# A change to a kernel

A Trainium2 kernel in raw Bass. Each change is traced through the code before it is run; then its result is given, and at the end why.

## The inputs

From the reference program:

~~~python
kernel_name = 'mk_flamingo_gated_d1_seqx_r8_45d129'
~~~

The reference program's inputs, by name, type and shape:

~~~text
x: float32 [2, 256, 256]
ctx_512: float32 [2, 512, 64]
g_xattn: float32 [1]
g_ffn: float32 [1]
L0_xattn_Wq: float32 [2048, 256]
L0_xattn_w_kc_q: float32 [16, 128, 192]
L0_xattn_w_kc_kv: float32 [16, 128, 64]
L0_xattn_W_qr: float32 [16, 192, 64]
L0_xattn_W_kr: float32 [16, 64, 64]
L0_xattn_Wo: float32 [256, 2048]
L0_ffn_gate_w: float32 [64, 256]
L0_ffn_gu_w: float32 [64, 128, 256]
L0_ffn_dp_w: float32 [64, 256, 64]
L0_ffn_sh_gate_w: float32 [64, 256]
L0_ffn_sh_up_w: float32 [64, 256]
L0_ffn_sh_down_w: float32 [256, 64]
L0_ffn_sh_gate1_w: float32 [1, 256]
~~~

## The kernel

This version passes the check below. Parts that the changes do not touch are left out, as marked.

~~~python
from contextlib import ExitStack
import concourse.bass as bass
from concourse import mybir
from concourse.alu_op_type import AluOpType as ALU
F32 = mybir.dt.float32
F32R = mybir.dt.float32r
ACT = mybir.ActivationFunctionType
AX = mybir.AxisListType.X
P = 128
B, S, DIM = 2, 256, 256
L, DC = 512, 64
H, HK, CQ, R = 16, 128, 192, 64
E, EI, TOPK = 64, 64, 8
LN_EPS = 1e-5
TOK = B * S
NT = TOK // P
NC = DIM // P
NS = S // P
NL = L // P
HP = H // 2
QH = CQ // 2
TILES = B * 2 * NS
EP = E // 2
NP = EP + 1
# ... lines 25 to 27 left out
GU = NC * 2 * P
FW = GU + DIM
RING = 4
CI, CC, CS, CZ = 0, P, P + NL * DC, P + 2 * NL * DC
CONSTS = CZ + E
def gated_cross_attention_moe(nc, x, ctx, consts, gains, w_fold_r, w_fold_a, w_fold_b, gate_w, shared_gate1, w_experts, out):
    with ExitStack() as stack:
        def sb(name, shape, dt=F32):
            return stack.enter_context(nc.sbuf_tensor(name, shape, dt))
        def sem(name):
            return stack.enter_context(nc.semaphore(name))
        bank = [stack.enter_context(nc.psum_tensor(f"bank{i}", [P, 512], F32)) for i in range(8)]
        x_sb = sb("x_sb", [P, NT, DIM])
        ctx_sb = sb("ctx_sb", [P, B, NL, DC])
        con = sb("con", [P, CONSTS])
        gain_raw = sb("gain_raw", [P, 2])
        gain = sb("gain", [P, 2])
        eps = sb("eps", [P, 1])
        gate_raw = sb("gate_raw", [P, NC, E])
        gate_hl = sb("gate_hl", [P, NC, 2, E], F32R)
        g1_raw = sb("g1_raw", [P, NC, P])
        g1_hi = sb("g1_hi", [P, NC, P], F32R)
        g1_lo = sb("g1_lo", [P, NC, P], F32R)
        stats = sb("stats", [P, NT, 6])
        meanvar = sb("meanvar", [P, NT, 2])
        stdev = sb("stdev", [P, NT])
        rstd = sb("rstd", [P, NT])
        normed = sb("normed", [P, NT, DIM])
        nT_hi = sb("nT_hi", [P, NC, TOK], F32R)
        nT_lo = sb("nT_lo", [P, NC, TOK], F32R)
        kv = sb("kv", [P, B * NL, 2, DC])
        rot = sb("rot", [P, B * NL, DC])
        K_hi = sb("K_hi", [P, B, L], F32R)
        K_lo = sb("K_lo", [P, B, L], F32R)
        raw_r = sb("raw_r", [QH, W1COLS])
        raw_a = sb("raw_a", [P, W2COLS])
        raw_b = sb("raw_b", [P, W3COLS])
        rT = sb("rT", [P, HK])
        foldF = sb("foldF", [P, 2, DC])
        A_hi = sb("A_hi", [P, NC, P], F32R)
        A_lo = sb("A_lo", [P, NC, P], F32R)
        Bout = sb("Bout", [P, HP, DIM])
        Q = [sb(f"Q{h}", [P, TOK], F32R) for h in range(2)]
        nmax = sb("nmax", [P, TILES])
        rsum = sb("rsum", [P, TILES])
        rinv = sb("rinv", [P, TILES])
        prob = [sb(f"prob{i}", [P, L]) for i in range(4)]
        probT = [[sb(f"probT{b}{h}", [P, NL, S]) for h in range(2)] for b in range(B)]
        ctxT = sb("ctxT", [P, HP, TOK])
        x1 = sb("x1", [P, NT, DIM])
# ... lines 78 to 98 left out
        outT = sb("outT", [P, NC, TOK])
        fin = sb("fin", [P, NT, DIM])
        ident = con[:, CI:CI + P]
        cos = con[:, CC:CC + NL * DC].rearrange("p (l d) -> p l d", l=NL)
        sin = con[:, CS:CS + NL * DC].rearrange("p (l d) -> p l d", l=NL)
        stacked = con[:, CZ:CZ + E]
        names = """x_loaded ctx_loaded con_loaded raw_r_loaded raw_a_loaded raw_b_loaded small_loaded out_stored
            eps_set stat1 mv1 sd1 rstd1 norm1 xT1 xhi1 xlo1
            rope_cos rope_sin rope_done kT_made k_hi k_lo
            rT_made rT_copied F_made F_copied A_made A_hi_made A_lo_made B_made B_copied
            q_made q_hi q_lo scored max_made exp_made inv_made normalised transposed probT_copied
            attended ctx_copied gain_made gain_done
            out_made x1_made stat2 mv2 sd2 rstd2 norm2 xT2 xhi2 xlo2
            gate_hi gate_lo g1_split g1_rest logits_made logits_copied top_made cut_made shift_made chosen_made expl_made
            picked_made sum_made pinv_made route_made routeT_made routeT_hi routeT_lo
            w_hi w_lo pick_made gate_mm up_mm weight_mm silu_made shared_g_made gu_made weighted_made in_hi_made
            in_ready down_mm outT_copied outT_t fin_made""".split()
        s = {n: sem(n) for n in names}
        ffn_loaded = [sem(f"ffn_loaded{i}") for i in range(RING)]
        block = stack.enter_context(nc.Block())
        wr_r = w_fold_r.rearrange("t p n -> p t n")
        wa_r = w_fold_a.rearrange("t p n -> p t n")
        wb_r = w_fold_b.rearrange("t p n -> p t n")
        wf_r = w_experts.rearrange("t p n -> p t n")
        def tile_of(i):
            return i // (2 * NS), i // NS % 2, i % NS
        def dyn(ap3, t):
            return ap3[:, bass.ds(t, 1), :].rearrange("p a n -> p (a n)")
        @block.sync
        def _(sp):
            def load_r(t):
                sp.dma_start(raw_r[:, :], dyn(wr_r, t)).then_inc(s["raw_r_loaded"], 16)
            def load_a(t):
                sp.dma_start(raw_a[:, :], dyn(wa_r, t)).then_inc(s["raw_a_loaded"], 16)
            def load_b(t):
                sp.dma_start(raw_b[:, :], dyn(wb_r, t)).then_inc(s["raw_b_loaded"], 16)
            sp.dma_start(x_sb[:, :, :], x).then_inc(s["x_loaded"], 16)
            load_r(0)
            load_a(0)
            sp.dma_start(con[:, :], consts).then_inc(s["con_loaded"], 16)
            sp.dma_start(ctx_sb[:, :, :, :], ctx).then_inc(s["ctx_loaded"], 16)
            load_b(0)
            sp.dma_start(gain_raw[:, :], gains).then_inc(s["small_loaded"], 16)
            sp.dma_start(gate_raw[:, :, :], gate_w).then_inc(s["small_loaded"], 16)
            sp.dma_start(g1_raw[:, :, :], shared_gate1).then_inc(s["small_loaded"], 16)
            for q in range(RING):
                sp.dma_start(ffn_raw[q][:, :], dyn(wf_r, q)).then_inc(ffn_loaded[q], 16)
            with sp.Fori(1, HP) as t:
                sp.wait_ge(s["rT_made"], t)
                load_r(t)
                sp.wait_ge(s["A_made"], t)
                load_a(t)
                sp.wait_ge(s["B_made"], t)
                load_b(t)
            with sp.Fori(0, (NP - 1 - RING) // RING) as u:
                for j in range(RING):
                    sp.wait_ge(s["w_lo"], u * RING + j + 1)
                    sp.dma_start(ffn_raw[j][:, :], dyn(wf_r, u * RING + j + RING)).then_inc(ffn_loaded[j], 16)
            for q in range(NP - 1 - (NP - 1) % RING, NP):
                sp.wait_ge(s["w_lo"], q - RING + 1)
                sp.dma_start(ffn_raw[q % RING][:, :], wf_r[:, q, :]).then_inc(ffn_loaded[q % RING], 16)
            for tt in range(NT):
                sp.wait_ge(s["fin_made"], tt + 1)
                sp.dma_start(out[:, tt, :], fin[:, tt, :]).then_inc(s["out_stored"], 16)
            sp.wait_ge(s["out_stored"], 16 * NT)
        @block.gpsimd
        def _(pool):
            def split_lo(slot, q):
                pool.wait_ge(s["w_hi"], q + 1)
                nc.gpsimd.tensor_tensor(ffn_lo[slot][:, :], ffn_raw[slot][:, :], ffn_hi[slot][:, :].bitcast(F32),
                                        ALU.subtract).then_inc(s["w_lo"], 1)
            pool.wait_ge(s["small_loaded"], 48)
            pool.wait_ge(s["gate_hi"], 1)
            nc.gpsimd.tensor_tensor(gate_hl[:, :, 1, :], gate_raw[:, :, :], gate_hl[:, :, 0, :].bitcast(F32),
                                    ALU.subtract).then_inc(s["gate_lo"], 1)
            pool.wait_ge(s["g1_split"], 1)
            nc.gpsimd.tensor_tensor(g1_lo[:, :, :], g1_raw[:, :, :], g1_hi[:, :, :].bitcast(F32),
                                    ALU.subtract).then_inc(s["g1_rest"], 1)
            for q in range(2):
                split_lo(q, q)
            with pool.Fori(0, (NP - 1) // RING - 1) as u:
                for j in range(RING):
                    split_lo((2 + j) % RING, u * RING + j + 2)
            for q in range(NP - 1 - RING + 2, NP):
                split_lo(q % RING, q)
        @block.scalar
        def _(act):
            def copy(dst, src, done):
                nc.scalar.activation(dst, src, ACT.Copy).then_inc(s[done], 1)
            act.wait_ge(s["mv1"], NT)
            nc.scalar.activation(stdev[:, :], meanvar[:, :, 1], ACT.Sqrt, bias=eps[:, 0:1]).then_inc(s["sd1"], 1)
            act.preload_act_table(ACT.Exp)
            def fold_hi(t):
                act.wait_ge(s["A_made"], t + 1)
                copy(A_hi[:, :, :], bank[6][:, 0:NC * P].rearrange("p (c n) -> p c n", c=NC), "A_hi_made")
            def split_nT_hi(tt, b, made, done):
                act.wait_ge(s[made], tt + 1)
                copy(nT_hi[:, :, tt * P:(tt + 1) * P], bank[b][:, 0:NC * P].rearrange("p (c n) -> p c n", c=NC), done)
            for b in range(B):
                act.wait_ge(s["kT_made"], b + 1)
                copy(K_hi[:, b, :], bank[b][:, :], "k_hi")
            for tt in range(NT):
                split_nT_hi(tt, 2 + tt % 2, "xT1", "xhi1")
            fold_hi(0)
            def q_hi(t, h):
                act.wait_ge(s["q_made"], t + 1)
                copy(Q[h][0:DC, :], bank[5][DC * h:DC * h + DC, :], "q_hi")
            for h in range(2):
                q_hi(0, h)
            act.wait_ge(s["small_loaded"], 48)
            copy(gate_hl[:, :, 0, :], gate_raw[:, :, :], "gate_hi")
            copy(g1_hi[:, :, :], g1_raw[:, :, :], "g1_split")
            nc.scalar.activation(gain[:, :], gain_raw[:, :], ACT.Tanh).then_inc(s["gain_done"], 1)
            def exponentials(t, i):
                act.wait_ge(s["max_made"], t * TILES + i + 1)
                nc.scalar.activation(prob[i % 4][:, :], bank[i % 2][:, :], ACT.Exp, bias=nmax[:, i:i + 1],
                                     accum_out=rsum[:, i:i + 1]).then_inc(s["exp_made"], 1)
            def copy_probT(t, i):
                b, h, sc = tile_of(i)
                act.wait_ge(s["transposed"], t * TILES + i + 1)
                copy(probT[b][h][:, :, sc * P:(sc + 1) * P], bank[2 + i % 2][:, :].rearrange("p (l n) -> p l n", l=NL),
                     "probT_copied")
            def copy_ctx(t, b):
                act.wait_ge(s["attended"], t * B + b + 1)
                copy(dyn(ctxT[:, :, b * S:(b + 1) * S], t), bank[4][:, 0:S], "ctx_copied")
            def pair(t, first, last):
                for i in range(TILES):
                    if i == 0 and not first:
                        q_hi(t, 1)
                    if i == 6 and not last:
                        q_hi(t + 1, 0)
                    exponentials(t, i)
                    if i >= 2:
                        copy_probT(t, i - 2)
                    elif not first:
                        copy_probT(t - 1, TILES + i - 2)
                    if not first and i in (1, 5):
                        copy_ctx(t - 1, i // 4)
                    if not last:
                        if i == 3:
                            fold_hi(t + 1)
            pair(0, True, False)
            with act.Fori(1, HP - 1) as t:
                pair(t, False, False)
            pair(HP - 1, False, True)
            copy_probT(HP - 1, TILES - 2)
            copy_probT(HP - 1, TILES - 1)
            copy_ctx(HP - 1, 0)
            copy_ctx(HP - 1, 1)
            def weights_hi(slot, q):
                act.wait_ge(ffn_loaded[slot], (q // RING) * 16 + 16)
                copy(ffn_hi[slot][:, :], ffn_raw[slot][:, :], "w_hi")
            weights_hi(0, 0)
            weights_hi(1, 1)
            for tt in range(NT):
                act.wait_ge(s["mv2"], tt + 1)
                nc.scalar.activation(stdev[:, tt:tt + 1], meanvar[:, tt, 1:2], ACT.Sqrt,
                                     bias=eps[:, 0:1]).then_inc(s["sd2"], 1)
                if tt:
                    split_nT_hi(tt - 1, 4 + (tt - 1) % 2, "xT2", "xhi2")
            act.preload_act_table(ACT.Exp)
            split_nT_hi(NT - 1, 4 + (NT - 1) % 2, "xT2", "xhi2")
            act.wait_ge(s["shift_made"], 1)
            nc.scalar.activation(expl[:, :, :], shifted[:, :, :], ACT.Exp).then_inc(s["expl_made"], 1)
            act.wait_ge(s["weight_mm"], 1)
            nc.scalar.activation(shared_g[:, :], bank[4][:, :], ACT.Sigmoid).then_inc(s["shared_g_made"], 1)
            act.preload_act_table(ACT.Silu)
            def silu(j, q, first=False):
                act.wait_ge(s["gate_mm"], q + 1)
                if not first:
                    act.wait_ge(s["gu_made"], q - 1)
                nc.scalar.activation(act_g[j % 2][:, :], bank[j % 2][:, :], ACT.Silu).then_inc(s["silu_made"], 1)
            def make_pick(slot, q):
                src = stacked[:, bass.ds((q - 1) * 2, 2)]
                nc.scalar.activation(pick[slot][:, :].rearrange("p (e n) -> p e n", e=2),
                                     src.unsqueeze(2).to_broadcast([P, 2, EI]), ACT.Copy).then_inc(s["pick_made"], 1)
            def ffn_pair(j, q):
                silu(j, q)
            silu(0, 0, first=True)
            act.wait_ge(s["routeT_made"], 1)
            copy(routeT[0:E, :], bank[5][0:E, :], "routeT_hi")
            make_pick(1, 1)
            make_pick(2, 2)
            weights_hi(2, 2)
            def step(j, q, ahead=True):
                silu(j, q)
                if ahead:
                    act.wait_ge(s["down_mm"], q - 1)
                    slot = (j + 2) % RING
                    act.wait_ge(ffn_loaded[slot], ((j + 2) // RING) * 16 + (q - j) * (16 // RING) + 16)
                    copy(ffn_hi[slot][:, :], ffn_raw[slot][:, :], "w_hi")
                    make_pick(slot, q + 2)
            silu(1, 1, first=True)
            act.wait_ge(ffn_loaded[3], 16)
            copy(ffn_hi[3][:, :], ffn_raw[3][:, :], "w_hi")
            make_pick(3, 3)
            for j in range(2, RING):
                step(j, j)
            step(RING, RING)
            with act.Fori(1, (NP - 1) // RING - 1) as u:
                for j in range(1, RING + 1):
                    step(j, u * RING + j)
            for q in range(NP - RING, NP):
                step((q - 1) % RING + 1 if False else q, q, ahead=q + 2 < NP)
            for c in range(NC):
                act.wait_ge(s["down_mm"], NP)
                if c == 0:
                    copy(outT[:, c, :], bank[6 + c][:, :], "outT_copied")
        @block.vector
        def _(dve):
            v = nc.vector
            def hold(name, n):
                dve.wait_ge(s[name], n)
            v.memset(eps[:, :], LN_EPS).then_inc(s["eps_set"], 1)
            hold("x_loaded", 16)
            for tt in range(NT):
                v.bn_stats(stats[:, tt, :], x_sb[:, tt, :]).then_inc(s["stat1"], 1)
            for tt in range(NT):
                hold("stat1", tt + 1)
                v.bn_aggr(meanvar[:, tt, :], stats[:, tt, :]).then_inc(s["mv1"], 1)
            hold("sd1", 1)
            v.reciprocal(rstd[:, :], stdev[:, :]).then_inc(s["rstd1"], 1)
            hold("rstd1", 1)
            for tt in range(NT):
                v.tensor_scalar(normed[:, tt, :], x_sb[:, tt, :], meanvar[:, tt, 0:1], rstd[:, tt:tt + 1],
                                ALU.subtract, ALU.mult).then_inc(s["norm1"], 1)
            hold("con_loaded", 16)
            hold("ctx_loaded", 16)
            half = DC // 2
            for b in range(B):
                rows = slice(b * NL, (b + 1) * NL)
                v.tensor_tensor(rot[:, rows, 0:half], ctx_sb[:, b, :, half:DC], sin[:, :, 0:half],
                                ALU.mult).then_inc(s["rope_sin"], 1)
                v.tensor_tensor(rot[:, rows, half:DC], ctx_sb[:, b, :, 0:half], sin[:, :, half:DC],
                                ALU.mult).then_inc(s["rope_sin"], 1)
                v.tensor_tensor(kv[:, rows, 0, :], ctx_sb[:, b, :, :], cos, ALU.mult).then_inc(s["rope_cos"], 1)
            for b in range(B):
                rows = slice(b * NL, (b + 1) * NL)
                hold("rope_sin", 2 * b + 2)
                hold("rope_cos", b + 1)
                v.tensor_tensor(kv[:, rows, 1, :], kv[:, rows, 0, :], rot[:, rows, :], ALU.add)
                v.tensor_tensor(kv[:, rows, 0, :], kv[:, rows, 0, :], rot[:, rows, :],
                                ALU.add).then_inc(s["rope_done"], 1)
            def copy_rT(t):
                hold("rT_made", t + 1)
                v.tensor_copy(rT[:, :], bank[6][:, 0:HK]).then_inc(s["rT_copied"], 1)
            def copy_F(t):
                hold("F_made", t + 1)
                v.tensor_copy(foldF[:, 0, :], bank[6][:, 0:DC]).then_inc(s["F_copied"], 1)
                v.tensor_copy(foldF[:, 1, :], bank[7][:, 0:DC]).then_inc(s["F_copied"], 1)
            def copy_B(t):
                hold("B_made", t + 1)
                v.tensor_copy(dyn(Bout, t), bank[7][:, DIM:2 * DIM]).then_inc(s["B_copied"], 1)
            def fold_lo(t):
                hold("A_hi_made", t + 1)
                v.tensor_tensor(A_lo[:, :, :], bank[6][:, 0:NC * P].rearrange("p (c n) -> p c n", c=NC),
                                A_hi[:, :, :].bitcast(F32), ALU.subtract).then_inc(s["A_lo_made"], 1)
            def q_lo(t, h):
                hold("q_hi", 2 * t + h + 1)
                v.tensor_tensor(Q[h][DC:P, :], bank[5][DC * h:DC * h + DC, :], Q[h][0:DC, :].bitcast(F32),
                                ALU.subtract).then_inc(s["q_lo"], 1)
            def split_nT_lo(tt, b, hi, done):
                hold(hi, tt + 1)
                v.tensor_tensor(nT_lo[:, :, tt * P:(tt + 1) * P],
                                bank[b][:, 0:NC * P].rearrange("p (c n) -> p c n", c=NC),
                                nT_hi[:, :, tt * P:(tt + 1) * P].bitcast(F32), ALU.subtract).then_inc(s[done], 1)
            copy_rT(0)
            copy_F(0)
            for b in range(B):
                hold("k_hi", b + 1)
                v.tensor_tensor(K_lo[:, b, :], bank[b][:, :], K_hi[:, b, :].bitcast(F32),
                                ALU.subtract).then_inc(s["k_lo"], 1)
            for tt in range(NT):
                split_nT_lo(tt, 2 + tt % 2, "xhi1", "xlo1")
            fold_lo(0)
            for h in range(2):
                q_lo(0, h)
            copy_B(0)
            def row_max(t, i):
                hold("scored", t * TILES + i + 1)
                v.tensor_reduce(nmax[:, i:i + 1], bank[i % 2][:, :], AX, ALU.max, negate=True).then_inc(s["max_made"], 1)
            def invert(t, i):
                hold("exp_made", t * TILES + i + 1)
                v.reciprocal(rinv[:, i:i + 1], rsum[:, i:i + 1]).then_inc(s["inv_made"], 1)
            def normalise(t, i):
                hold("inv_made", t * TILES + i + 1)
                v.tensor_scalar(prob[i % 4][:, :], prob[i % 4][:, :], rinv[:, i:i + 1], None,
                                ALU.mult).then_inc(s["normalised"], 1)
            def pair(t, first, last):
                for i in range(TILES):
                    row_max(t, i)
                    if i:
                        normalise(t, i - 1)
                    elif not first:
                        normalise(t - 1, TILES - 1)
                        q_lo(t, 1)
                    if not last:
                        if i == 0:
                            copy_rT(t + 1)
                        if i == 1:
                            copy_F(t + 1)
                        if i == 2:
                            copy_B(t + 1)
                        if i == 3:
                            fold_lo(t + 1)
                        if i == 6:
                            q_lo(t + 1, 0)
                    invert(t, i)
            pair(0, True, False)
            with dve.Fori(1, HP - 1) as t:
                pair(t, False, False)
            pair(HP - 1, False, True)
            normalise(HP - 1, TILES - 1)
            hold("gain_done", 1)
            for tt in range(NT):
                hold("out_made", tt + 1)
                v.scalar_tensor_tensor(out=x1[:, tt, :], in0=bank[tt % 2][:, 0:DIM], scalar=gain[:, 0:1],
                                       in1=x_sb[:, tt, :], op0=ALU.mult, op1=ALU.add).then_inc(s["x1_made"], 1)
                hold("x1_made", tt + 1)
                v.bn_stats(stats[:, tt, :], x1[:, tt, :]).then_inc(s["stat2"], 1)
                hold("stat2", tt + 1)
                v.bn_aggr(meanvar[:, tt, :], stats[:, tt, :]).then_inc(s["mv2"], 1)
                hold("sd2", tt + 1)
                v.reciprocal(rstd[:, tt:tt + 1], stdev[:, tt:tt + 1]).then_inc(s["rstd2"], 1)
                hold("rstd2", tt + 1)
                v.tensor_scalar(normed[:, tt, :], x1[:, tt, :], meanvar[:, tt, 0:1], rstd[:, tt:tt + 1],
                                ALU.subtract, ALU.mult).then_inc(s["norm2"], 1)
                if tt:
                    split_nT_lo(tt - 1, 4 + (tt - 1) % 2, "xhi2", "xlo2")
# ... lines 428 to 435 left out
            v.tensor_tensor(shifted[:, :, :], logit[:, :, :], top8[:, :, 0:1].to_broadcast([P, NT, E]),
                            ALU.subtract).then_inc(s["shift_made"], 1)
            for tt in range(NT):
                v.match_replace(cut[:, tt, :], top8[:, tt, :], logit[:, tt, :], -3.0e38).then_inc(s["cut_made"], 1)
# ... lines 440 to 442 left out
            hold("expl_made", 1)
            v.tensor_tensor(picked[:, :, :], expl[:, :, :], chosen[:, :, :], ALU.mult).then_inc(s["picked_made"], 1)
            hold("picked_made", 1)
            v.tensor_reduce(psumw[:, :], picked[:, :, :], AX, ALU.add).then_inc(s["sum_made"], 1)
            hold("sum_made", 1)
            v.reciprocal(pinv[:, :], psumw[:, :]).then_inc(s["pinv_made"], 1)
            hold("pinv_made", 1)
            v.tensor_tensor(route[:, :, :], picked[:, :, :], pinv[:, :].unsqueeze(2).to_broadcast([P, NT, E]),
                            ALU.mult).then_inc(s["route_made"], 1)
            def inner(j, q, first=False, weight=None):
                hold("silu_made", q + 1)
                hold("up_mm", q + 1)
                v.tensor_tensor(gu[j % 2][:, :], act_g[j % 2][:, :], bank[2 + j % 2][:, :],
                                ALU.mult).then_inc(s["gu_made"], 1)
                if weight is None:
                    hold("weight_mm", q + 1)
# ... lines 459 to 467 left out
                v.tensor_tensor(in_lo[j % 2][:, :], weighted[j % 2][:, :], in_hi[j % 2][:, :].bitcast(F32),
                                ALU.subtract).then_inc(s["in_ready"], 1)
            hold("shared_g_made", 1)
            inner(0, 0, first=True, weight=shared_g[:, :])
            hold("routeT_hi", 1)
            v.tensor_tensor(routeT[E:2 * E, :], bank[5][0:E, :], routeT[0:E, :].bitcast(F32),
                            ALU.subtract).then_inc(s["routeT_lo"], 1)
            inner(1, 1, first=True)
            for q in range(2, RING + 1):
# ... lines 477 to 482 left out
            for tt in range(NT):
                hold("outT_t", tt + 1)
                v.scalar_tensor_tensor(out=fin[:, tt, :], in0=bank[tt][:, 0:DIM], scalar=gain[:, 1:2],
                                       in1=x1[:, tt, :], op0=ALU.mult, op1=ALU.add).then_inc(s["fin_made"], 1)
        @block.tensor
        def _(pe):
            mm = nc.tensor.matmul
            def hold(name, n):
                pe.wait_ge(s[name], n)
            def fold_r(t):
                hold("raw_r_loaded", t * 16 + 16)
                for c in range(2):
                    for h in range(2):
                        at = (2 * h + c) * (R + HK)
                        last = mm(bank[6][R * h:R * h + R, 0:HK], raw_r[:, at:at + R], raw_r[:, at + R:at + R + HK],
                                  start=(c == 0), stop=(c == 1))
                last.then_inc(s["rT_made"], 1)
            def fold_f(t):
                hold("rT_copied", t + 1)
                hold("raw_a_loaded", t * 16 + 16)
                for h in range(2):
                    last = mm(bank[6 + h][:, 0:DC], rT[R * h:R * h + R, :], raw_a[R * h:R * h + R, 0:DC],
                              start=True, stop=True)
                last.then_inc(s["F_made"], 1)
            def fold_a(t):
                hold("F_copied", 2 * t + 2)
                for h in range(2):
                    for c in range(NC):
                        at = DC + h * DIM + c * P
                        last = mm(bank[6][:, c * P + h * DC:c * P + (h + 1) * DC], raw_a[:, at:at + P],
                                  foldF[:, h, :], start=True, stop=True)
                last.then_inc(s["A_made"], 1)
            def fold_b(t, last_copied=True):
                hold("raw_b_loaded", t * 16 + 16)
                if last_copied:
                    hold("B_copied", t)
                for h in range(2):
                    at = h * (DC + DIM)
                    last = mm(bank[7][DC * h:DC * h + DC, DIM:2 * DIM], raw_b[:, at:at + DC],
                              raw_b[:, at + DC:at + DC + DIM], start=True, stop=True)
                last.then_inc(s["B_made"], 1)
            parts = [(A_hi, nT_hi, c) for c in range(NC)] + [(A_hi, nT_lo, c) for c in range(NC)] \
                + [(A_lo, nT_hi, c) for c in range(NC)]
            def queries(t, which):
                if which == 0:
                    hold("A_hi_made", t + 1)
                    hold("A_lo_made", t + 1)
                for n in range(3 * which, 3 * which + 3):
                    w, y, c = parts[n]
                    last = mm(bank[5][:, :], w[:, c, :], y[:, c, :], start=(n == 0), stop=(n == 5))
                if which:
                    last.then_inc(s["q_made"], 1)
            fold_r(0)
            fold_f(0)
            hold("con_loaded", 16)
            for b in range(B):
                hold("rope_done", b + 1)
                for c in range(NL):
                    last = nc.tensor.transpose(bank[b][:, c * P:(c + 1) * P],
                                               kv[:, b * NL + c, :, :].rearrange("p a d -> p (a d)"), ident)
                last.then_inc(s["kT_made"], 1)
            def transpose_normed(tt, b, norm, done):
                hold(norm, tt + 1)
                for c in range(NC):
                    last = nc.tensor.transpose(bank[b][:, c * P:(c + 1) * P], normed[:, tt, c * P:(c + 1) * P], ident)
                last.then_inc(s[done], 1)
            for tt in range(NT):
                if tt >= 2:
                    hold("xlo1", tt - 1)
                transpose_normed(tt, 2 + tt % 2, "norm1", "xT1")
            fold_a(0)
            hold("xlo1", NT)
            queries(0, 0)
            queries(0, 1)
            fold_b(0, last_copied=False)
            hold("k_lo", B)
            def scores(t, i):
                b, h, sc = tile_of(i)
                if b == 0 and sc == 0:
                    hold("q_lo", 2 * t + h + 1)
                rows = slice(b * S + sc * P, b * S + (sc + 1) * P)
                mm(bank[i % 2][:, :], Q[h][:, rows], K_hi[:, b, :], start=True, stop=False)
                mm(bank[i % 2][:, :], Q[h][:, rows], K_lo[:, b, :], start=False, stop=True).then_inc(s["scored"], 1)
            def transposes(t, i, free=True):
                if free:
                    hold("probT_copied", t * TILES + i - 1)
                hold("normalised", t * TILES + i + 1)
                for c in range(NL):
                    last = nc.tensor.transpose(bank[2 + i % 2][:, c * P:(c + 1) * P], prob[i % 4][:, c * P:(c + 1) * P],
                                               ident)
                last.then_inc(s["transposed"], 1)
            def attend(t, b, chunks, free=True):
                if chunks[0] == 0:
                    hold("probT_copied", t * TILES + (b + 1) * 2 * NS)
                    if free:
                        hold("ctx_copied", t * B + b)
                for c in chunks:
                    for h in range(2):
                        last = mm(bank[4][DC * h:DC * h + DC, 0:S], kv[:, b * NL + c, 0, :], probT[b][h][:, c, :],
                                  start=(c == 0), stop=(c == NL - 1))
                if chunks[-1] == NL - 1:
                    last.then_inc(s["attended"], 1)
            first_half, second_half = range(NL // 2), range(NL // 2, NL)
            def pair(t, first, last):
                for i in range(TILES):
                    if not first or i >= 2:
                        hold("exp_made", t * TILES + i - 1)
                    scores(t, i)
                    if not last and i == 0:
                        fold_r(t + 1)
                    if i >= 2:
                        transposes(t, i - 2, free=not first or i >= 4)
                    elif not first:
                        transposes(t - 1, TILES + i - 2)
                    if not last:
                        if i == 1:
                            fold_b(t + 1)
                            fold_f(t + 1)
                        if i == 2:
                            fold_a(t + 1)
                        if i == 5:
                            queries(t + 1, 0)
                            queries(t + 1, 1)
                    if not first and i in (3, 4):
                        attend(t - 1, 1, (first_half, second_half)[i - 3])
                    if i >= 6:
                        attend(t, 0, (first_half, second_half)[i - 6], free=not first)
            pair(0, True, False)
            with pe.Fori(1, HP - 1) as t:
# ... lines 612 to 643 left out
            def three_parts(dst, hi, lo, done):
                n = 0
                for c in range(NC):
                    for w, y in ((hi(c), nT_hi), (hi(c), nT_lo), (lo(c), nT_hi)):
                        last = mm(dst, w, y[:, c, :], start=(n == 0), stop=(n == 3 * NC - 1))
                        n += 1
                last.then_inc(s[done], 1)
            def gate_up(j, q, free=True):
                slot = j % RING
                hold("w_lo", q + 1)
                for k, (b, done, used) in enumerate(((j % 2, "gate_mm", "silu_made"), (2 + j % 2, "up_mm", "gu_made"))):
                    if free:
                        hold(used, q - 1)
                    three_parts(bank[b][:, :],
                                lambda c: ffn_hi[slot][:, (2 * c + k) * P:(2 * c + k + 1) * P],
                                lambda c: ffn_lo[slot][:, (2 * c + k) * P:(2 * c + k + 1) * P], done)
            def weight(j, q, free=True):
                hold("pick_made", q)
                if free:
                    hold("weighted_made", q - 1)
                mm(bank[4 + j % 2][:, :], pick[j % RING][:, :], routeT[:, :], start=True,
                   stop=True).then_inc(s["weight_mm"], 1)
            def down(j, q, first=False, last_pair=False):
                hold("in_ready", q + 1)
                slot = j % RING
                for c in range(NC):
                    rows = slice(GU + c * P, GU + (c + 1) * P)
                    for n, (w, y) in enumerate(((ffn_hi, in_hi), (ffn_hi, in_lo), (ffn_lo, in_hi))):
                        last = mm(bank[6 + c][:, :], w[slot][:, rows], y[j % 2][:, :], start=(first and n == 0),
                                  stop=(last_pair and n == 2), skip_group_check=True)
                last.then_inc(s["down_mm"], 1)
# ... lines 675 to 702 left out
def kernel(x, ctx_512, g_xattn, g_ffn, L0_xattn_Wq, L0_xattn_w_kc_q, L0_xattn_w_kc_kv, L0_xattn_W_qr, L0_xattn_W_kr,
# ... lines 704 to 715 left out
    cos = np.repeat(np.cos(angle), 2, axis=-1)
    sin = np.repeat(np.sin(angle), 2, axis=-1)
    sin = np.concatenate([-sin[:, :DC // 2], sin[:, DC // 2:]], axis=-1)
    rows = lambda a: a.reshape(NL, P, DC).transpose(1, 0, 2).reshape(P, NL * DC)
# ... lines 720 to 744 left out
    for name, a in arrays.items():
        a = np.ascontiguousarray(a)
        ins[f"in_{name}"] = a
        args.append(nc.dram_tensor(f"in_{name}", a.shape, mybir.dt.from_np(a.dtype), kind="ExternalInput").ap())
    out = nc.dram_tensor("result", (TOK, DIM), F32, kind="ExternalOutput").ap()
# ... lines 750 to 753 left out
~~~

## The check

Each version is built for the chip and then run in the instruction-level simulator with its race detector on. The run must end, and the outputs must be finite and agree with the reference within bounds. A version can fail by a data race, a semaphore race, a deadlock, NaN or inf, wrong values, a read of memory that it has not written, or a refusal by the build. The simulator fills memory that was never written with NaN and refuses most reads of bytes that still belong to an earlier tile. The race detector takes semaphore waits and drains, with what follows from them, as order. Queue order serves between TensorE's matmuls and transposes, except in the row-tile case below; on another engine it does not order a compute instruction's write after an earlier compute instruction's read, whatever the distance. It also counts as data races, when nothing orders them, two engines on one PSUM bank and 32-partition quadrant, reads included; two matmuls from different row tiles of one tiling mode into one bank and quadrant; and two Pool instructions in which different Q7 cores both read or both write the same 16 partitions, the cores being counted from each operand's start partition. A wait on an engine's compute instruction covers its earlier compute instructions. Most reads of SBUF or PSUM bytes last written under another tensor's name are refused, padding included.

## Change 1, to the kernel above

~~~diff
--- before.py
+++ after.py
@@ -57,6 +57,7 @@
         nT_lo = sb("nT_lo", [P, NC, TOK], F32R)
         kv = sb("kv", [P, B * NL, 2, DC])
         rot = sb("rot", [P, B * NL, DC])
+        turned = sb("turned", [P, B * NL, DC])
         K_hi = sb("K_hi", [P, B, L], F32R)
         K_lo = sb("K_lo", [P, B, L], F32R)
         raw_r = sb("raw_r", [QH, W1COLS])
@@ -104,7 +105,7 @@
         stacked = con[:, CZ:CZ + E]
         names = """x_loaded ctx_loaded con_loaded raw_r_loaded raw_a_loaded raw_b_loaded small_loaded out_stored
             eps_set stat1 mv1 sd1 rstd1 norm1 xT1 xhi1 xlo1
-            rope_cos rope_sin rope_done kT_made k_hi k_lo
+            rope_part rope_done rope_twin kT_made k_hi k_lo
             rT_made rT_copied F_made F_copied A_made A_hi_made A_lo_made B_made B_copied
             q_made q_hi q_lo scored max_made exp_made inv_made normalised transposed probT_copied
             attended ctx_copied gain_made gain_done
@@ -132,9 +133,11 @@
                 sp.dma_start(raw_a[:, :], dyn(wa_r, t)).then_inc(s["raw_a_loaded"], 16)
             def load_b(t):
                 sp.dma_start(raw_b[:, :], dyn(wb_r, t)).then_inc(s["raw_b_loaded"], 16)
-            sp.dma_start(x_sb[:, :, :], x).then_inc(s["x_loaded"], 16)
             load_r(0)
             load_a(0)
+            for b in range(B):
+                rows = slice(b * NS, (b + 1) * NS)
+                sp.dma_start(x_sb[:, rows, :], x[:, rows, :]).then_inc(s["x_loaded"], 16)
             sp.dma_start(con[:, :], consts).then_inc(s["con_loaded"], 16)
             sp.dma_start(ctx_sb[:, :, :, :], ctx).then_inc(s["ctx_loaded"], 16)
             load_b(0)
@@ -167,6 +170,19 @@
                 pool.wait_ge(s["w_hi"], q + 1)
                 nc.gpsimd.tensor_tensor(ffn_lo[slot][:, :], ffn_raw[slot][:, :], ffn_hi[slot][:, :].bitcast(F32),
                                         ALU.subtract).then_inc(s["w_lo"], 1)
+            half = DC // 2
+            add, mult, tt_ = ALU.add, ALU.mult, nc.gpsimd.tensor_tensor
+            pool.wait_ge(s["con_loaded"], 16)
+            pool.wait_ge(s["ctx_loaded"], 16)
+            for b in range(B):
+                rows = slice(b * NL, (b + 1) * NL)
+                tt_(rot[:, rows, 0:half], ctx_sb[:, b, :, half:DC], sin[:, :, 0:half], mult).then_inc(s["rope_part"], 1)
+                tt_(rot[:, rows, half:DC], ctx_sb[:, b, :, 0:half], sin[:, :, half:DC], mult).then_inc(s["rope_part"], 1)
+                tt_(turned[:, rows, :], ctx_sb[:, b, :, :], cos, mult).then_inc(s["rope_part"], 1)
+                pool.wait_ge(s["rope_part"], 3 * b + 3)
+                tt_(kv[:, rows, 0, :], turned[:, rows, :], rot[:, rows, :], add).then_inc(s["rope_done"], 1)
+                if b:
+                    tt_(kv[:, rows, 1, :], turned[:, rows, :], rot[:, rows, :], add).then_inc(s["rope_done"], 1)
             pool.wait_ge(s["small_loaded"], 48)
             pool.wait_ge(s["gate_hi"], 1)
             nc.gpsimd.tensor_tensor(gate_hl[:, :, 1, :], gate_raw[:, :, :], gate_hl[:, :, 0, :].bitcast(F32),
@@ -185,30 +201,33 @@
         def _(act):
             def copy(dst, src, done):
                 nc.scalar.activation(dst, src, ACT.Copy).then_inc(s[done], 1)
-            act.wait_ge(s["mv1"], NT)
-            nc.scalar.activation(stdev[:, :], meanvar[:, :, 1], ACT.Sqrt, bias=eps[:, 0:1]).then_inc(s["sd1"], 1)
-            act.preload_act_table(ACT.Exp)
+            for b in range(B):
+                rows = slice(b * NS, (b + 1) * NS)
+                act.wait_ge(s["mv1"], (b + 1) * NS)
+                nc.scalar.activation(stdev[:, rows], meanvar[:, rows, 1], ACT.Sqrt,
+                                     bias=eps[:, 0:1]).then_inc(s["sd1"], 1)
             def fold_hi(t):
                 act.wait_ge(s["A_made"], t + 1)
                 copy(A_hi[:, :, :], bank[6][:, 0:NC * P].rearrange("p (c n) -> p c n", c=NC), "A_hi_made")
             def split_nT_hi(tt, b, made, done):
                 act.wait_ge(s[made], tt + 1)
                 copy(nT_hi[:, :, tt * P:(tt + 1) * P], bank[b][:, 0:NC * P].rearrange("p (c n) -> p c n", c=NC), done)
-            for b in range(B):
+            def K_split_hi(b):
                 act.wait_ge(s["kT_made"], b + 1)
-                copy(K_hi[:, b, :], bank[b][:, :], "k_hi")
-            for tt in range(NT):
-                split_nT_hi(tt, 2 + tt % 2, "xT1", "xhi1")
-            fold_hi(0)
+                copy(K_hi[:, b, :], bank[2 * b][:, :], "k_hi")
             def q_hi(t, h):
                 act.wait_ge(s["q_made"], t + 1)
                 copy(Q[h][0:DC, :], bank[5][DC * h:DC * h + DC, :], "q_hi")
-            for h in range(2):
-                q_hi(0, h)
+            fold_hi(0)
+            for tt in range(NT):
+                split_nT_hi(tt, 1 + tt, "xT1", "xhi1")
+            K_split_hi(0)
+            act.preload_act_table(ACT.Exp)
             act.wait_ge(s["small_loaded"], 48)
             copy(gate_hl[:, :, 0, :], gate_raw[:, :, :], "gate_hi")
             copy(g1_hi[:, :, :], g1_raw[:, :, :], "g1_split")
             nc.scalar.activation(gain[:, :], gain_raw[:, :], ACT.Tanh).then_inc(s["gain_done"], 1)
+            q_hi(0, 0)
             def exponentials(t, i):
                 act.wait_ge(s["max_made"], t * TILES + i + 1)
                 nc.scalar.activation(prob[i % 4][:, :], bank[i % 2][:, :], ACT.Exp, bias=nmax[:, i:i + 1],
@@ -223,8 +242,10 @@
                 copy(dyn(ctxT[:, :, b * S:(b + 1) * S], t), bank[4][:, 0:S], "ctx_copied")
             def pair(t, first, last):
                 for i in range(TILES):
-                    if i == 0 and not first:
+                    if i == 0:
                         q_hi(t, 1)
+                    if i == 1 and first:
+                        K_split_hi(1)
                     if i == 6 and not last:
                         q_hi(t + 1, 0)
                     exponentials(t, i)
@@ -310,35 +331,6 @@
             def hold(name, n):
                 dve.wait_ge(s[name], n)
             v.memset(eps[:, :], LN_EPS).then_inc(s["eps_set"], 1)
-            hold("x_loaded", 16)
-            for tt in range(NT):
-                v.bn_stats(stats[:, tt, :], x_sb[:, tt, :]).then_inc(s["stat1"], 1)
-            for tt in range(NT):
-                hold("stat1", tt + 1)
-                v.bn_aggr(meanvar[:, tt, :], stats[:, tt, :]).then_inc(s["mv1"], 1)
-            hold("sd1", 1)
-            v.reciprocal(rstd[:, :], stdev[:, :]).then_inc(s["rstd1"], 1)
-            hold("rstd1", 1)
-            for tt in range(NT):
-                v.tensor_scalar(normed[:, tt, :], x_sb[:, tt, :], meanvar[:, tt, 0:1], rstd[:, tt:tt + 1],
-                                ALU.subtract, ALU.mult).then_inc(s["norm1"], 1)
-            hold("con_loaded", 16)
-            hold("ctx_loaded", 16)
-            half = DC // 2
-            for b in range(B):
-                rows = slice(b * NL, (b + 1) * NL)
-                v.tensor_tensor(rot[:, rows, 0:half], ctx_sb[:, b, :, half:DC], sin[:, :, 0:half],
-                                ALU.mult).then_inc(s["rope_sin"], 1)
-                v.tensor_tensor(rot[:, rows, half:DC], ctx_sb[:, b, :, 0:half], sin[:, :, half:DC],
-                                ALU.mult).then_inc(s["rope_sin"], 1)
-                v.tensor_tensor(kv[:, rows, 0, :], ctx_sb[:, b, :, :], cos, ALU.mult).then_inc(s["rope_cos"], 1)
-            for b in range(B):
-                rows = slice(b * NL, (b + 1) * NL)
-                hold("rope_sin", 2 * b + 2)
-                hold("rope_cos", b + 1)
-                v.tensor_tensor(kv[:, rows, 1, :], kv[:, rows, 0, :], rot[:, rows, :], ALU.add)
-                v.tensor_tensor(kv[:, rows, 0, :], kv[:, rows, 0, :], rot[:, rows, :],
-                                ALU.add).then_inc(s["rope_done"], 1)
             def copy_rT(t):
                 hold("rT_made", t + 1)
                 v.tensor_copy(rT[:, :], bank[6][:, 0:HK]).then_inc(s["rT_copied"], 1)
@@ -362,17 +354,40 @@
                 v.tensor_tensor(nT_lo[:, :, tt * P:(tt + 1) * P],
                                 bank[b][:, 0:NC * P].rearrange("p (c n) -> p c n", c=NC),
                                 nT_hi[:, :, tt * P:(tt + 1) * P].bitcast(F32), ALU.subtract).then_inc(s[done], 1)
+            def K_split_lo(b):
+                hold("k_hi", b + 1)
+                v.tensor_tensor(K_lo[:, b, :], bank[2 * b][:, :], K_hi[:, b, :].bitcast(F32),
+                                ALU.subtract).then_inc(s["k_lo"], 1)
+            def variances(b):
+                hold("x_loaded", 16 * (b + 1))
+                for tt in range(b * NS, (b + 1) * NS):
+                    v.bn_stats(stats[:, tt, :], x_sb[:, tt, :]).then_inc(s["stat1"], 1)
+                for tt in range(b * NS, (b + 1) * NS):
+                    hold("stat1", tt + 1)
+                    v.bn_aggr(meanvar[:, tt, :], stats[:, tt, :]).then_inc(s["mv1"], 1)
+            def normed_rows(b):
+                rows = slice(b * NS, (b + 1) * NS)
+                hold("sd1", b + 1)
+                v.reciprocal(rstd[:, rows], stdev[:, rows]).then_inc(s["rstd1"], 1)
+                hold("rstd1", b + 1)
+                for tt in range(b * NS, (b + 1) * NS):
+                    v.tensor_scalar(normed[:, tt, :], x_sb[:, tt, :], meanvar[:, tt, 0:1], rstd[:, tt:tt + 1],
+                                    ALU.subtract, ALU.mult).then_inc(s["norm1"], 1)
             copy_rT(0)
+            variances(0)
             copy_F(0)
-            for b in range(B):
-                hold("k_hi", b + 1)
-                v.tensor_tensor(K_lo[:, b, :], bank[b][:, :], K_hi[:, b, :].bitcast(F32),
-                                ALU.subtract).then_inc(s["k_lo"], 1)
-            for tt in range(NT):
-                split_nT_lo(tt, 2 + tt % 2, "xhi1", "xlo1")
+            variances(1)
+            normed_rows(0)
+            normed_rows(1)
             fold_lo(0)
-            for h in range(2):
-                q_lo(0, h)
+            for tt in range(2):
+                split_nT_lo(tt, 1 + tt, "xhi1", "xlo1")
+            hold("rope_part", 3)
+            v.tensor_tensor(kv[:, 0:NL, 1, :], turned[:, 0:NL, :], rot[:, 0:NL, :], ALU.add).then_inc(s["rope_twin"], 1)
+            for tt in range(2, NT):
+                split_nT_lo(tt, 1 + tt, "xhi1", "xlo1")
+            K_split_lo(0)
+            q_lo(0, 0)
             copy_B(0)
             def row_max(t, i):
                 hold("scored", t * TILES + i + 1)
@@ -389,9 +404,12 @@
                     row_max(t, i)
                     if i:
                         normalise(t, i - 1)
-                    elif not first:
-                        normalise(t - 1, TILES - 1)
+                    else:
+                        if not first:
+                            normalise(t - 1, TILES - 1)
                         q_lo(t, 1)
+                    if first and i == 1:
+                        K_split_lo(1)
                     if not last:
                         if i == 0:
                             copy_rT(t + 1)
@@ -532,34 +550,38 @@
                     last = mm(bank[5][:, :], w[:, c, :], y[:, c, :], start=(n == 0), stop=(n == 5))
                 if which:
                     last.then_inc(s["q_made"], 1)
-            fold_r(0)
-            fold_f(0)
-            hold("con_loaded", 16)
-            for b in range(B):
-                hold("rope_done", b + 1)
-                for c in range(NL):
-                    last = nc.tensor.transpose(bank[b][:, c * P:(c + 1) * P],
-                                               kv[:, b * NL + c, :, :].rearrange("p a d -> p (a d)"), ident)
-                last.then_inc(s["kT_made"], 1)
             def transpose_normed(tt, b, norm, done):
                 hold(norm, tt + 1)
                 for c in range(NC):
                     last = nc.tensor.transpose(bank[b][:, c * P:(c + 1) * P], normed[:, tt, c * P:(c + 1) * P], ident)
                 last.then_inc(s[done], 1)
-            for tt in range(NT):
-                if tt >= 2:
-                    hold("xlo1", tt - 1)
-                transpose_normed(tt, 2 + tt % 2, "norm1", "xT1")
+            def transpose_keys(b):
+                hold("rope_done", 2 * b + 1)
+                if b == 0:
+                    hold("rope_twin", 1)
+                for c in range(NL):
+                    last = nc.tensor.transpose(bank[2 * b][:, c * P:(c + 1) * P],
+                                               kv[:, b * NL + c, :, :].rearrange("p a d -> p (a d)"), ident)
+                last.then_inc(s["kT_made"], 1)
+            fold_r(0)
+            fold_f(0)
             fold_a(0)
+            hold("con_loaded", 16)
+            for tt in range(NT):
+                transpose_normed(tt, 1 + tt, "norm1", "xT1")
+            transpose_keys(0)
             hold("xlo1", NT)
             queries(0, 0)
             queries(0, 1)
             fold_b(0, last_copied=False)
-            hold("k_lo", B)
-            def scores(t, i):
+            transpose_keys(1)
+            hold("k_lo", 1)
+            def scores(t, i, first):
                 b, h, sc = tile_of(i)
                 if b == 0 and sc == 0:
                     hold("q_lo", 2 * t + h + 1)
+                if first and b == 1:
+                    hold("k_lo", B)
                 rows = slice(b * S + sc * P, b * S + (sc + 1) * P)
                 mm(bank[i % 2][:, :], Q[h][:, rows], K_hi[:, b, :], start=True, stop=False)
                 mm(bank[i % 2][:, :], Q[h][:, rows], K_lo[:, b, :], start=False, stop=True).then_inc(s["scored"], 1)
@@ -587,7 +609,7 @@
                 for i in range(TILES):
                     if not first or i >= 2:
                         hold("exp_made", t * TILES + i - 1)
-                    scores(t, i)
+                    scores(t, i, first)
                     if not last and i == 0:
                         fold_r(t + 1)
                     if i >= 2:
~~~

### Trace

1. Hunks in order.
- A new SBUF tensor `turned` of [P, B*NL, DC].
- Semaphores `rope_cos` and `rope_sin` become `rope_part`, and `rope_twin` is new.
- On sync, the single `x_sb` load becomes two loads of NS row tiles each. Both increment `x_loaded` by 16 and are issued after `load_r(0)` and `load_a(0)`.
- Pool takes over the rope and writes `rot`, `turned`, `kv`.
- Scalar takes Sqrt in two halves. nT_hi now reads banks 1..4, K_hi reads bank 2*b, and K_split_hi(1) and q_hi(0,1) move into pair 0.
- Vector gets `variances`, `normed_rows` and a twin add, and K_split_lo(1) moves into pair 0.
- PE has its prologue reordered, with keys in banks 0 and 2 and `scores(t, i, first)`.

2. Space. `turned` holds 8*64*4 = 2048 bytes per partition. That growth is small, and the total cannot be formed from the printed lines.

3. The x loads. `sp.dma_start(x_sb[:, rows, :], x[:, rows, :]).then_inc(s["x_loaded"], 16)` runs for b=0 (rows 0:2) and b=1 (rows 2:4), with no wait between the two. The reader is `hold("x_loaded", 16 * (b + 1))`: variances(0) waits for 16 and variances(1) for 32. Can 16 be reached without the whole first load?
The Trainium skill's DMA page says that a DMA counts its semaphore up by one per SDMA engine, and that the engines finish independently. It also says that with two DMAs in flight on one semaphore, early completions of the later one can fill the count. Both loads span 128 partitions, so k=16. One engine may post for both loads before another posts for the first. So 16 can be a mixture, and bn_stats on tiles 0 and 1 may read bytes that have not landed. Nothing on sync orders the second issue after the first completion, so this wait can be met by different increments.

4. Do the other load waits share this fault? `small_loaded` is waited for only at 48, the total of its three loads. `out_stored` is waited for only at 16*NT. Each later `load_r` is issued after `rT_made`, which follows the earlier load's wait, and `ffn_loaded` has one semaphore per slot. The partial wait on `x_loaded` is the only one in the printed lines.

5. Pool rope. For b=0, three multiplies raise `rope_part` to 3, and `pool.wait_ge(s["rope_part"], 3 * b + 3)` precedes the add. For b=1 the wait is for 6. The b=1 increments are issued only after the wait for 3, so the vector wait `hold("rope_part", 3)` cannot be met by them. Every operand is F32 in SBUF and starts at partition 0, so each Q7 core keeps to its own partitions. `rope_done` reaches 1 after b=0, then 2 and 3 after b=1, so `2 * b + 1` gives 1 and 3. The b=0 twin half of `kv` is written on vector under `rope_twin`, which transpose_keys(0) waits for. Every `kv` byte has a writer before its read.

6. Norm. `mv1` is 2 and then 4, and `sd1` is 1 and then 2. In order, vector runs copy_rT(0), variances(0), copy_F(0), variances(1), normed_rows. Of the vector's work, PE's fold_f(0) needs only copy_rT and PE's fold_a(0) needs copy_F, so there is no cycle. The `eps` memset precedes bn_aggr on the vector queue, and the `mv1` wait covers it.

7. Prologue banks. Normed tiles go to banks 1, 2, 3, 4. Keys b=0 go to bank 0, and keys b=1 go to bank 2 after `hold("xlo1", NT)`, which covers the nT readers. Scores i=0 write bank 0 after `hold("k_lo", 1)`. Scores i=1 write bank 1, cleared by xlo1. Bank 4 is next used by attend, also after xlo1.

8. Pair 0 and bank 2. K_split_hi(1) sits at scalar i=1, after exponentials(0). K_split_lo(1) sits at vector i=1, after normalise(0). Does PE wait for them before it reuses bank 2? At i=2, PE runs `hold("exp_made", 1)`. Then scores(0,2), with tile (b,h,sc) = (0,1,0), holds `q_lo` 2. Then transposes(0,0,free=False) holds only `normalised` 1 and writes `bank[2 + i % 2]`, which is bank 2.
The hold on `k_lo` B occurs only for `first and b == 1`, that is from i=4 on. Vector's order at i=1 is row_max(1), normalise(0), K_split_lo(1), so `normalised` = 1 does not cover the split. `exp_made` = 1 does not cover K_split_hi(1) either.

9. Could an indirect wait cover it? At i=0 and i=1 PE's fold_r(1), fold_b(1) and fold_f(1) wait for loads, `B_copied` 1 and `rT_copied` 2. The copy_rT(1) is at vector i=0, earlier than the split. copy_F(1) follows the split, but fold_a(1), which waits for it, is issued after the transposes. So PE's write to bank 2 is unordered with the scalar and vector reads of the b=1 keys. That is a data race and a bank conflict, and K_lo for b=1 may also come out wrong.

10. Deadlock. q_hi(0,1) at scalar i=0 needs only `q_made` 1. Vector row_max(0) needs the scores, which need `q_lo` 1 from q_lo(0,0). K_split_hi(1) needs `kT_made` 2, issued before pair 0. The pool's `gate_hi` wait is fed by scalar after K_split_hi(0), which needs the rope issued earlier on Pool. No cycle appears.

11. Weighing. Two faults stand. The `x_loaded` wait at 16 with two loads in flight is met at the very start, in variances(0), and exists on every schedule. The bank 2 race is met later, in pair 0 at i=2. The earlier one is a wait that increments of either DMA can meet, so a semaphore race is the forecast, with the data race as the alternative should the two loads of one queue be taken as ordered.

Verdict before the run: it fails with a semaphore race (chance of passing: 4 in 100).

### Result

The version failed with a semaphore race.

~~~text
SemaphoreRace: DVE (I-578) waits for semaphore $100 x_loaded >= 16, which can be met by SP (I-54) (incremented it to 16) and also by SP (I-55) (incremented it to 32): on hardware the wait may pass after either.
~~~

## Trying a fix

Step 3: DVE (I-578) is `variances(0)` waiting for 16, met by SP (I-54) or SP (I-55), the two unordered halves of `x_sb`. Each half needs its own semaphore. Step 8 holds too: `transposes(0, 0)` needs `k_lo` 2 before it overwrites bank 2.

~~~diff
--- before.py
+++ after.py
@@ -104,5 +104,5 @@
         sin = con[:, CS:CS + NL * DC].rearrange("p (l d) -> p l d", l=NL)
         stacked = con[:, CZ:CZ + E]
-        names = """x_loaded ctx_loaded con_loaded raw_r_loaded raw_a_loaded raw_b_loaded small_loaded out_stored
+        names = """x_loaded0 x_loaded1 ctx_loaded con_loaded raw_r_loaded raw_a_loaded raw_b_loaded small_loaded out_stored
             eps_set stat1 mv1 sd1 rstd1 norm1 xT1 xhi1 xlo1
             rope_part rope_done rope_twin kT_made k_hi k_lo
@@ -138,5 +138,5 @@
             for b in range(B):
                 rows = slice(b * NS, (b + 1) * NS)
-                sp.dma_start(x_sb[:, rows, :], x[:, rows, :]).then_inc(s["x_loaded"], 16)
+                sp.dma_start(x_sb[:, rows, :], x[:, rows, :]).then_inc(s[f"x_loaded{b}"], 16)
             sp.dma_start(con[:, :], consts).then_inc(s["con_loaded"], 16)
             sp.dma_start(ctx_sb[:, :, :, :], ctx).then_inc(s["ctx_loaded"], 16)
@@ -360,5 +360,5 @@
                                 ALU.subtract).then_inc(s["k_lo"], 1)
             def variances(b):
-                hold("x_loaded", 16 * (b + 1))
+                hold(f"x_loaded{b}", 16)
                 for tt in range(b * NS, (b + 1) * NS):
                     v.bn_stats(stats[:, tt, :], x_sb[:, tt, :]).then_inc(s["stat1"], 1)
@@ -581,5 +581,5 @@
                 if b == 0 and sc == 0:
                     hold("q_lo", 2 * t + h + 1)
-                if first and b == 1:
+                if first and i == 2:
                     hold("k_lo", B)
                 rows = slice(b * S + sc * P, b * S + (sc + 1) * P)
~~~

Each `x_sb` half is now waited for at its own full count of 16. At i=2 the `k_lo` wait precedes `transposes(0, 0)`, and it still precedes the b=1 scores from i=4. It cannot deadlock: `K_split_lo(1)` needs `scored` 2, `q_hi` 2, `exp_made` 1, `rT_made` 2 and `k_hi` 2, all fed by PE work before i=2. One more semaphore is used. What remains is a third fault in the reordered prologue or a left-out line that names `x_loaded`. Chance of passing: 88 in 100.

The patched version passed the check.

The run confirms that the patched version passes the check; it was not run on a chip. The patch cures the `x_loaded` fault and keeps the split load. The moved `k_lo` wait has no run of its own, so it is argued from the code only. It stands before `scores(0, 2)`, which does not read the b=1 keys, and so gives up a possible overlap. Directly before `transposes(0, 0)` would be enough.

## Why change 1 failed

The rule is in the Trainium skill's DMA page: the engines of a load finish independently, so a load that is waited for by itself, while another whose issue nothing orders after its completion may be in flight, needs a semaphore of its own. A shared semaphore serves where the wait is for the total of all its loads, as with `small_loaded` at 48. Before the change, one load and one wait for its full 16 protected the read of `x_sb`. A chip would be exposed too: `bn_stats` could read rows of `x_sb` that have not landed. That was not run on a chip.

The trace in hindsight. Step 3 decided it, by the real cause.

The result settles the doubt in step 11: the checker does not take the increments of these two loads on one queue as ordered.

The second fault, steps 8 and 9, stands in the failing code, but no run reported it. The patched version lacks it: `hold("k_lo", B)` now stands at `first and i == 2`, before the transposes. `k_lo` 2 covers the scalar read as well, since `K_split_lo(1)` waits for `k_hi` 2.

To carry over. When several loads that may be in flight together raise one semaphore, whether or not they were split from one load, check every wait below their total: such a count does not show which load has landed.
